# A change to a kernel

A Trainium2 kernel in raw Bass. Each change is traced through the code before it is run; then its result is given, and at the end why.

## The inputs

The reference program's inputs, by name, type and shape:

~~~text
x: float32 [4, 512, 512]
ctx_2048: float32 [4, 512, 512]
L0_ffn_attn_norm_w: float32 [512]
L0_ffn_q_w: float32 [2048, 512]
L0_ffn_k_w: float32 [512, 512]
L0_ffn_v_w: float32 [512, 512]
L0_ffn_o_w: float32 [512, 2048]
L0_ffn_q_norm_w: float32 [128]
L0_ffn_k_norm_w: float32 [128]
L0_ffn_ffn_norm_w: float32 [512]
L0_ffn_gate_w: float32 [8, 512]
L0_ffn_wg: float32 [8, 352, 512]
L0_ffn_wu: float32 [8, 352, 512]
L0_ffn_wd: float32 [8, 512, 352]
~~~

## The kernel

This version passes the check below. Parts that the changes do not touch are left out, as marked.

~~~python
import concourse.bass as bass
from concourse import mybir
from contextlib import ExitStack
F32 = mybir.dt.float32
F32R = mybir.dt.float32r
BF16 = mybir.dt.bfloat16
U32 = mybir.dt.uint32
I32 = mybir.dt.int32
ALU = mybir.AluOpType
ACT = mybir.ActivationFunctionType
AX = mybir.AxisListType
B, S, D = 4, 512, 512
P = 128
NT = B * S // P
TT = S // P
KC = D // P
HD = 128
HQ, HKV = 16, 4
G = HQ // HKV
E, I = 8, 352
# ... lines 21 to 28 left out
class Steps:
    def __init__(self, engine, sem, base=0):
        self.engine, self.sem, self.base, self.n = engine, sem, base, 0
    def done(self, ins):
        self.n += 1
        ins.then_inc(self.sem, 1)
    def wait(self):
        self.engine.wait_ge(self.sem, self.base + self.n)
    def chain(self, ins):
        self.done(ins)
        self.wait()
def wait_apart(engine, passed, sem, value):
    engine.wait_ge(sem, value)
    engine.sem_inc(passed, 1)
# ... lines 43 to 45 left out
    for _ in range(3):
# ... lines 47 to 56 left out
        hT_dram = nc.dram_tensor("hT_scratch", (B, P, 2 * KC * S), F32, kind="Internal").ap()
# ... lines 58 to 60 left out
            tokT = [moe.enter_context(nc.sbuf_tensor(f"tokT_{n}", [P, KC, B * S], F32R)) for n in ("hi", "lo")]
# ... lines 62 to 64 left out
def quant_projection(nc, x, ctxT, w_attn, ident_d, acc, ident, identb, x1_dram, hT_dram):
    with ExitStack() as ctx:
        def sb(name, shape, dt=F32):
            return ctx.enter_context(nc.sbuf_tensor(name, shape, dt))
        def sem(name):
            return ctx.enter_context(nc.semaphore(name))
# ... lines 71 to 96 left out
        hT = [sb(f"hT_{n}", [P, KC, S], F32R) for n in ("hi", "lo")]
# ... lines 98 to 100 left out
        const_in, ctx_in, x_in = sem("const_in"), [sem(f"ctx_in{i}") for i in range(B)], [sem(f"x_in{i}") for i in range(B)]
        identb_ready, ctx_colmax, ctx_max = sem("identb_ready"), sem("ctx_colmax"), sem("ctx_max")
        passed = sem("passed1")
# ... lines 104 to 164 left out
        def _(pe):
# ... lines 166 to 189 left out
        def _(dve):
            pre = Steps(dve, dve_step)
# ... lines 192 to 206 left out
            with dve.Fori(0, B) as b:
# ... lines 208 to 249 left out
                wait_apart(dve, passed, part_used, TT * KC * (b + 1))
# ... lines 251 to 259 left out
                nc.vector.tensor_scalar(var[:, :], var[:, :], 1e-6, None, ALU.add).then_inc(x1_ready, 1)
                dve.wait_ge(x1_ready, b + 1)
                rsqrt(nc, own.chain, rstd[:, :], var[:, :], t1[:, :], t2[:, :])
                for t in range(TT):
                    nc.vector.tensor_scalar(hn[:, t, :], acc[:, bass.ds(b * TT + t, 1), :].rearrange("p a d -> p (a d)"),
                                            rstd[:, t:t + 1], None, ALU.mult).then_inc(hn_ready, 1)
                for t in range(TT):
                    dve.wait_ge(hi_ready, TT * b + t + 1)
                    for k in range(KC):
                        last = nc.vector.scalar_tensor_tensor(hT[1][:, k, t * P:(t + 1) * P], trh[t % 2][:, k * P:(k + 1) * P],
                                                              wcol[:, k:k + 1], hT[0][:, k, t * P:(t + 1) * P].bitcast(F32),
                                                              ALU.mult, ALU.subtract)
# ... lines 272 to 278 stand in the diff
            return ctx.enter_context(nc.sbuf_tensor(name, shape, dt))
        def sem(name):
            return ctx.enter_context(nc.semaphore(name))
        CH = 512
        NCH, RING, QKV = 10, 5, 6
        R = G * HD + HD
        KEYS = [(q + 1) * P for q in range(TT)]
# ... lines 286 to 304 stand in the diff
        n1, n2 = sb("n1", [P, TT * (G + 1)]), sb("n2", [P, TT * (G + 1)])
        scale = [sb(f"scale{i}", [P, TT, G]) for i in range(2)]
        nscale = [sb(f"nscale{i}", [P, TT, G]) for i in range(2)]
        top, bias = sb("top", [P, G * TT]), sb("bias", [P, G * TT])
# ... lines 309 to 328 stand in the diff
        def wkv(i, k):
# ... lines 330 to 339 stand in the diff
            sp.dma_start(prob[0][:, 1024:1024 + P], mask_d).then_inc(const_in, 16)
            for s in range(QKV):
# ... lines 342 to 399 stand in the diff
                    pe.wait_ge(kv_rotated, FREE[kv_rotated] + TT * j + t)
# ... lines 401 to 411 stand in the diff
                if i == 0:
                    pe.wait_ge(k_ready, j + 1)
                pe.wait_ge(qk_lo, FREE[qk_lo] + (G + 1) * j + i)
                at = G * HD if i == 0 else (i - 1) * HD
# ... lines 416 to 588 stand in the diff
                n, at, heads, name = (bank[1][:, 0:HD], G * HD, 1, "k") if kv else (bank[0][:, :], 0, G, "q")
                src = n.rearrange("p (h d) -> p h d", h=heads)
                if kv:
                    dve.wait_ge(kv_squared, FREE[kv_squared] + TT * j + t + 1)
                else:
                    dve.wait_ge(q_squared, FREE[q_squared] + TT * j + t + 1)
                    dve.wait_ge(rope_added, FREE[rope_added] + TT * j + t - 1)
                o = r[:, t, at:at + heads * HD].rearrange("p (h d) -> p h d", h=heads)
                o2 = rot[t % 2][:, at:at + heads * HD].rearrange("p (h d) -> p h d", h=heads)
                H = HD // 2
                c, s = tab[name, "c"][:, t, :], tab[name, "s"][:, t, :]
                nc.vector.tensor_tensor(o, src, c.unsqueeze(1).broadcast_to([P, heads, HD]), ALU.mult)
                nc.vector.tensor_tensor(o2[:, :, 0:H], src[:, :, H:HD], s[:, 0:H].unsqueeze(1).broadcast_to([P, heads, H]), ALU.mult)
                last = nc.vector.tensor_tensor(o2[:, :, H:HD], src[:, :, 0:H], s[:, H:HD].unsqueeze(1).broadcast_to([P, heads, H]), ALU.mult)
                if not kv:
                    last.then_inc(q_rotated, 1)
            def rest_kv(j, b, t):
# ... lines 606 to 715 stand in the diff
            return ctx.enter_context(nc.sbuf_tensor(name, shape, dt))
        def sem(name):
            return ctx.enter_context(nc.semaphore(name))
        x1 = sb("x1", [P, NT, D])
        wcol = sb("wcol2", [P, KC])
        gate = sb("gate", [P, KC, P])
        gs = [sb(f"gate_{n}", [P, KC, P], F32R) for n in ("hi", "lo")]
# ... lines 723 to 730 left out
        prob, chosen, rank = sb("rprob", [P, NT, E]), sb("chosen", [P, NT, E]), sb("rank", [P, NT, E])
# ... lines 732 to 735 left out
        const_in, x1_in = sem("rconst_in"), sem("x1_in")
        squares, hn_ready, tr_done, tok_hi, tok_lo = sem("squares"), sem("rhn_ready"), sem("rtr_done"), sem("tok_hi"), sem("tok_lo")
        gate_split, logit_done, lt_ready, lt_tr, logit_ready = (sem(n) for n in ("gate_split", "logit_done", "lt_ready", "lt_tr", "logit_ready"))
        shifted, exped, x1_added, own_sem = sem("shifted"), sem("exped"), sem("x1_added"), sem("rown")
        block = ctx.enter_context(nc.Block())
        @block.sync
        def _(sp):
# ... lines 743 to 747 left out
        def _(pool):
# ... lines 749 to 755 left out
        def _(act):
            act.wait_ge(const_in, 48)
            with act.Fori(0, B) as b:
                for t in range(TT):
                    last = nc.scalar.activation(junk[:, :], acc[:, bass.ds(b * TT + t, 1), :].rearrange("p a d -> p (a d)"), ACT.Square,
                                                accum_out=ms[:, t:t + 1])
                    last.then_inc(squares, 1)
                    act.wait_ge(squares, TT * b + t + 1)
                for t in range(TT):
                    act.wait_ge(tr_done, TT * b + t + 1)
                    for k in range(KC):
                        last = nc.scalar.activation(tokT[0][:, k, bass.ds(b * S + t * P, P)], tr[t % 2][:, k * P:(k + 1) * P], ACT.Copy,
                                                    scale=wcol[:, k:k + 1])
# ... lines 769 to 774 left out
        def _(pe):
# ... lines 776 to 795 left out
        def _(dve):
            pre = Steps(dve, own_sem)
# ... lines 798 to 842 left out
CW = 768
NCW = 6
def experts(nc, wexp, acc, tokT, combine, out):
    with ExitStack() as ctx:
        def sb(name, shape, dt=F32):
            return ctx.enter_context(nc.sbuf_tensor(name, shape, dt))
        def sem(name):
            return ctx.enter_context(nc.semaphore(name))
        stage = [sb(f"wstage{i}", [P, CW]) for i in range(2)]
        w = [[sb(f"we{i}_{n}", [P, NCW * CW], F32R) for n in ("hi", "lo")] for i in range(2)]
        gated = [sb(f"gated{i}", [P, S]) for i in range(2)]
        h = [[sb(f"h{i}_{n}", [P, IC, S], F32R) for n in ("hi", "lo")] for i in range(2)]
        bank = [ctx.enter_context(nc.psum_tensor(f"ebank{i}", [P, S], F32)) for i in range(8)]
        DOWN = 4
        stage_in = [sem(f"wstage_in{i}") for i in range(2)]
        passed = sem("passed3")
        w_hi, w_split, up_done, silu_done, gate_done = sem("we_hi"), sem("we_split"), sem("up_done"), sem("silu_done"), sem("gate_done")
        h_hi, h_lo, down_done, added, stored = sem("h_hi"), sem("h_lo"), sem("down_done"), sem("added"), sem("stored")
        FREE = {w_split: 2, gate_done: 2, h_lo: 2, down_done: 17, added: 4}
# ... lines 862 to 870 left out
        def _(sp):
# ... lines 872 to 881 left out
        def _(pool):
            with pool.Fori(0, E // 2) as g:
                for i in range(2 * NCW):
# ... lines 885 to 888 left out
                    sl = slice(c * CW, (c + 1) * CW)
# ... lines 890 to 893 left out
        def _(pe):
# ... lines 895 to 927 left out
        def _(act):
# ... lines 929 to 940 left out
        def _(dve):
            def add(g, n, t):
# ... lines 943 to 947 left out
            for s in (w_split, gate_done, h_lo, added):
                dve.sem_inc(s, FREE[s])
            with dve.Fori(0, E // 2) as g:
                for n in range(STEPS):
                    for c, downs in enumerate(((0,), (1, 2), (3,))):
# ... lines 953 to 955 left out
                        nc.vector.tensor_tensor(o[:, :], bank[2 * (k0 % 2) + 1][:, :], o[:, :], ALU.mult).then_inc(gate_done, 1)
                        dve.wait_ge(h_hi, IC * STEPS * g + k0 + 1)
                        nc.vector.tensor_tensor(h[n % 2][1][:, c, :], o[:, :], h[n % 2][0][:, c, :].bitcast(F32), ALU.subtract).then_inc(h_lo, 1)
# ... lines 959 to 963 left out
def kernel(x, ctx_2048, L0_ffn_attn_norm_w, L0_ffn_q_w, L0_ffn_k_w, L0_ffn_v_w, L0_ffn_o_w, L0_ffn_q_norm_w, L0_ffn_k_norm_w,
           L0_ffn_ffn_norm_w, L0_ffn_gate_w, L0_ffn_wg, L0_ffn_wu, L0_ffn_wd):
    import numpy as np
    import concourse.bacc as bacc
    from concourse.bass_utils import run_bass_kernel_spmd
    f = np.float32
    qT = np.asarray(L0_ffn_q_w).reshape(HKV, G * HD, D).transpose(0, 2, 1)
# ... lines 971 to 981 stand in the diff
        padded[:, :, :I] = np.asarray(a).transpose(0, 2, 1)
        padded = padded.reshape(E, KC, P, IP).transpose(0, 2, 1, 3).reshape(E, P, 2, CW)
        wexp[:, 2 * n:2 * n + 2] = padded.transpose(0, 2, 1, 3)
    padded = np.zeros((E, IP, D), f)
    padded[:, :I] = np.asarray(L0_ffn_wd).transpose(0, 2, 1)
    padded = padded.reshape(E, IC, P, D).transpose(0, 2, 1, 3).reshape(E, P, 2, CW)
    wexp[:, 4:6] = padded.transpose(0, 2, 1, 3)
# ... lines 989 to 993 left out
    mask = np.where(np.arange(P)[None, :] > np.arange(P)[:, None], f(-1e30), f(0.0)).astype(f)
# ... lines 995 to 1007 left out
~~~

## The check

Each version is built for the chip and then run in the instruction-level simulator with its race detector on. The run must end, and the outputs must be finite and agree with the reference within bounds. A version can fail by a data race, a semaphore race, a deadlock, NaN or inf, wrong values, a read of memory that it has not written, or a refusal by the build. The simulator fills memory that was never written with NaN and refuses most reads of bytes that still belong to an earlier tile. The race detector takes semaphore waits and drains, with what follows from them, as order. Queue order serves between TensorE's matmuls and transposes, except in the row-tile case below; on another engine it does not order a compute instruction's write after an earlier compute instruction's read, whatever the distance. It also counts as data races, when nothing orders them, two engines on one PSUM bank and 32-partition quadrant, reads included; two matmuls from different row tiles of one tiling mode into one bank and quadrant; and two Pool instructions in which different Q7 cores both read or both write the same 16 partitions, the cores being counted from each operand's start partition. A wait on an engine's compute instruction covers its earlier compute instructions. Most reads of SBUF or PSUM bytes last written under another tensor's name are refused, padding included.

## Change 1, to the kernel above

~~~diff
--- before.py
+++ after.py
@@ -272,7 +272,10 @@
                     last.then_inc(lo_ready, 1)
                 assert own.n == per_batch, own.n
 LOOP1_STEPS = 75
-ATTN_STEPS = 120
+FILL = {(0, 1): [("q", 0)], (0, 2): [("kv", 0)], (0, 3): [("q", 1)],
+        (1, 1): [("kv", 1)], (1, 2): [("q", 2)], (1, 3): [("kv", 2), ("o", 0)],
+        (2, 1): [("q", 3)], (2, 2): [("kv", 3)], (2, 3): [("o", 1)], (2, 4): [("n", 0)],
+        (3, 1): [("o", 2)], (3, 2): [("t", 0)], (3, 3): [("o", 3), ("t", 1), ("t", 2), ("t", 3)], (3, 4): [("t", 4)]}
 def attention(nc, wqkvo, qn, kn, cos, sin, mask_d, acc, ident, identb, hT_dram):
     with ExitStack() as ctx:
         def sb(name, shape, dt=F32):
@@ -286,19 +289,18 @@
         P_AT = [sum(KEYS[:q]) for q in range(TT)]
         QS = [S - j * P for j in range(TT)]
         PT_AT = [sum(QS[:j]) for j in range(TT)]
-        hT = [sb(f"hTb{i}", [P, 2, KC, S], F32R) for i in range(2)]
+        hT = sb("hTb", [P, 2, KC, S], F32R)
         stage = [sb(f"stage{i}", [P, CH]) for i in range(RING)]
         w = [sb(f"w_{n}", [P, NCH * CH], F32R) for n in ("hi", "lo")]
         tab = {(n, f): sb(f"tab_{n}_{f}", [P, TT, HD]) for n in "qk" for f in "cs"}
-        sq = sb("sq", [P, R])
         rot = [sb(f"rot{i}", [P, R]) for i in range(2)]
         r = sb("r", [P, TT, R])
         qT = [sb(f"qT_{n}", [P, G, S], F32R) for n in ("hi", "lo")]
-        kT = [sb(f"kT_{n}", [P, S], F32R) for n in ("hi", "lo")]
+        kT = [[sb(f"kT{i}_{n}", [P, S], F32R) for n in ("hi", "lo")] for i in range(2)]
         v = [[sb(f"v{i}_{n}", [P, TT, HD], F32R) for n in ("hi", "lo")] for i in range(2)]
         prob = [sb(f"prob{i}", [P, sum(KEYS)]) for i in range(2)]
         pT = [sb(f"pT_{n}", [P, sum(QS)], F32R) for n in ("hi", "lo")]
-        aT = [sb(f"aT_{n}", [P, G, S], F32R) for n in ("hi", "lo")]
+        aT = [[sb(f"aT{i}_{n}", [P, G, S], F32R) for n in ("hi", "lo")] for i in range(2)]
         mask = sb("mask", [P, P], BF16)
         ssum = sb("ssum", [P, TT, G + 1])
         rn = sb("rn", [P, TT, G + 1])
@@ -309,20 +311,19 @@
         total, rtotal = sb("total", [P, G * TT]), sb("rtotal", [P, G * TT])
         bank = [ctx.enter_context(nc.psum_tensor(f"bank{i}", [P, S], F32)) for i in range(8)]
         TR, SC, PT, PV = 2, 3, 5, 7
-        const_in, passed, maskf_ready = sem("const_in2"), sem("passed2"), sem("maskf_ready")
-        ht_in = [sem(f"ht_in{i}") for i in range(2)]
+        const_in, ht_in, mask_ready = sem("const_in2"), sem("ht_in"), sem("mask_ready")
         stage_in = [sem(f"stage_in{i}") for i in range(RING)]
         w_hi, w_split = sem("w_hi"), sem("w_split")
         projq, projkv = sem("projq"), sem("projkv")
-        q_squared, kv_squared, ssum_ready = sem("q_squared"), sem("kv_squared"), sem("ssum_ready")
+        q_squared, kv_squared = sem("q_squared"), sem("kv_squared")
         q_rotated, kv_rotated, rope_added, k_ready = sem("q_rotated"), sem("kv_rotated"), sem("rope_added"), sem("k_ready")
         qk_tr, qk_hi, qk_lo = sem("qk_tr"), sem("qk_hi"), sem("qk_lo")
         scored, biased, exp_done, inverted, prob_ready = sem("scored"), sem("biased"), sem("exp_done"), sem("inverted"), sem("prob_ready")
         pt_tr, pt_hi, pt_lo, pv_step = sem("pt_tr"), sem("pt_hi"), sem("pt_lo"), sem("pv_step")
         at_hi, at_lo, o_done, o_added = sem("at_hi"), sem("at_lo"), sem("o_done"), sem("o_added")
         dve_own = sem("dve_own")
-        FREE = {exp_done: 2, pt_lo: 2, pv_step: 4, at_lo: 1, o_added: 1, o_done: 1, projkv: 1, q_rotated: 1, q_squared: 1,
-                kv_rotated: 1, kv_squared: 1, ssum_ready: 1, rope_added: 2, qk_lo: 1}
+        FREE = {exp_done: 2, pt_lo: 2, pv_step: 4, at_lo: 1, o_added: 8, o_done: 5, projkv: 1, projq: 1, q_rotated: 1,
+                q_squared: 1, kv_rotated: 1, kv_squared: 1, rope_added: 2, qk_lo: 1}
         block = ctx.enter_context(nc.Block())
         def wq(i, k):
             return w[i][:, k * CH:(k + 1) * CH]
@@ -330,10 +331,27 @@
             return w[i][:, G * CH + k * 2 * HD:G * CH + (k + 1) * 2 * HD]
         def wo(i, h):
             return w[i][:, (QKV + h) * CH:(QKV + h + 1) * CH]
+        def batches(engine, attend):
+            attend(0, 0, True, False)
+            with engine.Fori(0, HKV - 1) as g:
+                for b in range(1, B):
+                    attend(g, b, False, False)
+                attend(g + 1, 0, False, False)
+            for b in range(1, B):
+                attend(HKV - 1, b, False, b == B - 1)
+        def fill(h, place, handlers, first, last):
+            for kind, i in FILL.get((h, place), ()):
+                if kind in handlers and not (first and kind == "o") and not (last and kind != "o"):
+                    handlers[kind](i)
         @block.sync
         def _(sp):
             def load(g, c, slot):
-                sp.dma_start(stage[slot][:, :], wqkvo[bass.ds(g, 1), c, :, :].rearrange("g p n -> (g p) n")).then_inc(stage_in[slot], 16)
+                src = wqkvo[g, c, :, :] if isinstance(g, int) else wqkvo[bass.ds(g, 1), c, :, :].rearrange("g p n -> (g p) n")
+                sp.dma_start(stage[slot][:, :], src).then_inc(stage_in[slot], 16)
+            def load_group(g, chunks):
+                for i in chunks:
+                    sp.wait_ge(w_split, NCH * g + QKV + i - RING + 1)
+                    load(g if i < NCH - QKV else g + 1, (QKV + i) % NCH, (QKV + i) % RING)
             for i, (norm, table) in enumerate(((qn, cos), (kn, sin))):
                 sp.dma_start(prob[i][:, 0:HD], norm.rearrange("(a d) -> a d", a=1).broadcast_to([P, HD])).then_inc(const_in, 16)
                 sp.dma_start(prob[i][:, 256:256 + TT * HD // 2], table).then_inc(const_in, 16)
@@ -342,58 +360,43 @@
                 if s >= RING:
                     sp.wait_ge(w_split, s - RING + 1)
                 load(0, s, s % RING)
-            with sp.Fori(0, HKV) as g:
-                for i in range(NCH):
-                    c = (QKV + i) % NCH
-                    sp.wait_ge(w_split, NCH * g + QKV + i - RING + 1)
-                    load(g if i < NCH - QKV else g + 1, c, (QKV + i) % RING)
-            sp.wait_ge(w_split, NCH * HKV + QKV)
+            with sp.Fori(0, HKV - 1) as g:
+                load_group(g, range(NCH))
+            load_group(HKV - 1, range(NCH - QKV))
+            sp.wait_ge(w_split, NCH * HKV)
         @block.gpsimd
         def _(pool):
-            def split(seq, c, slot, nth):
-                wait_apart(pool, passed, stage_in[slot], 16 * nth)
-                nc.gpsimd.tensor_copy(w[0][:, c * CH:(c + 1) * CH], stage[slot][:, :]).then_inc(w_hi, 1)
-                pool.wait_ge(w_hi, seq + 1)
-                nc.gpsimd.tensor_tensor(w[1][:, c * CH:(c + 1) * CH], stage[slot][:, :], w[0][:, c * CH:(c + 1) * CH].bitcast(F32),
-                                        ALU.subtract).then_inc(w_split, 1)
             def add_rope(j, t):
                 pool.wait_ge(kv_rotated, FREE[kv_rotated] + TT * j + t + 1)
                 nc.gpsimd.tensor_tensor(r[:, t, :], r[:, t, :], rot[t % 2][:, :], ALU.add).then_inc(rope_added, 1)
-            def normalise(it, h, q):
-                wait_apart(pool, passed, inverted, 16 * it + 4 * h + q + 1)
-                p = prob[h % 2][:, P_AT[q]:P_AT[q] + KEYS[q]]
-                nc.gpsimd.tensor_scalar(p, p, rtotal[:, 4 * h + q:4 * h + q + 1], None, ALU.mult).then_inc(prob_ready, 1)
+            def split_lo(s, c):
+                pool.wait_ge(w_hi, s + 1)
+                sl = slice(c * CH, (c + 1) * CH)
+                nc.gpsimd.tensor_tensor(w[1][:, sl], stage[c % RING][:, :], w[0][:, sl].bitcast(F32),
+                                        ALU.subtract).then_inc(w_split, 1)
+            def attend(g, b, first, last):
+                it = 4 * g + b
+                for h in range(G):
+                    for place in (1, 2, 3):
+                        fill(h, place, {"kv": lambda t: add_rope(it + 1, t)}, first, last)
+                if b == 0:
+                    for c in range(QKV, NCH):
+                        split_lo(NCH * g + c, c)
+                if b == 2 and not (isinstance(g, int) and g == HKV - 1):
+                    for c in range(QKV):
+                        split_lo(NCH * (g + 1) + c, c)
             pool.sem_inc(rope_added, FREE[rope_added])
-            for s in range(QKV):
-                split(s, s, s % RING, s // RING + 1)
-            with pool.Fori(0, HKV) as g:
-                for t in range(TT):
-                    add_rope(4 * g, t)
-                pool.wait_ge(o_done, FREE[o_done] + 4 * TT * g)
-                for i in range(NCH - QKV):
-                    s = QKV + i
-                    split(NCH * g + s, s, s % RING, 2 * g + s // RING + 1)
-                for b in range(B):
-                    it = 4 * g + b
-                    if b == B - 1:
-                        pool.wait_ge(projkv, FREE[projkv] + 4 * TT * (g + 1))
-                    for h in range(G):
-                        for q in range(3):
-                            normalise(it, h, q)
-                        if b < B - 1:
-                            add_rope(it + 1, h)
-                        normalise(it, h, 3)
-                        if b == B - 1:
-                            for c in (2 * h, 2 * h + 1):
-                                if c < QKV:
-                                    s = NCH + c
-                                    split(NCH * g + s, c, s % RING, 2 * g + s // RING + 1)
+            for c in range(QKV):
+                split_lo(c, c)
+            for t in range(TT):
+                add_rope(0, t)
+            batches(pool, attend)
         @block.tensor
         def _(pe):
             def project(g, b, t, kv):
                 j = 4 * g + b
                 if t == 0 and not kv:
-                    pe.wait_ge(ht_in[b % 2], 16 * (2 * g + b // 2 + 1))
+                    pe.wait_ge(ht_in, 16 * (j + 1))
                 if b == 0 and t == 0:
                     pe.wait_ge(w_split, NCH * g + (QKV if kv else G))
                 if kv:
@@ -401,11 +404,13 @@
                 else:
                     pe.wait_ge(q_rotated, FREE[q_rotated] + TT * j + t)
                 if t == 0:
-                    pe.wait_ge(o_added, FREE[o_added] + (TT * j if b == 0 else TT * (j - 1)))
+                    pe.wait_ge(o_added, TT * j)
+                if t == 3 and not kv:
+                    pe.wait_ge(o_added, (TT * j + 1))
                 o = bank[1][:, 0:2 * HD] if kv else bank[0][:, :]
                 for k in range(KC):
                     for n, (a, c) in enumerate(SPLITS):
-                        last = nc.tensor.matmul(o, hT[b % 2][:, a, k, t * P:(t + 1) * P], wkv(c, k) if kv else wq(c, k),
+                        last = nc.tensor.matmul(o, hT[:, a, k, t * P:(t + 1) * P], wkv(c, k) if kv else wq(c, k),
                                                 start=(k == 0 and n == 0), stop=(k == KC - 1 and n == 2))
                 last.then_inc(projkv if kv else projq, 1)
             def transpose_qk(j, i):
@@ -416,173 +421,181 @@
                 for t in range(TT):
                     last = nc.tensor.transpose(bank[TR][:, t * P:(t + 1) * P], r[:, t, at:at + HD], ident[:, :])
                 last.then_inc(qk_tr, 1)
-            def score(it, h, q):
+            def score(it, b, h, q):
                 if q == 0:
                     pe.wait_ge(qk_lo, FREE[qk_lo] + (G + 1) * it + h + 2)
                 pe.wait_ge(exp_done, FREE[exp_done] + 16 * it + 4 * h + q - 1)
                 o = bank[SC + q % 2]
                 for n, (a, c) in enumerate(SPLITS):
-                    nc.tensor.matmul(o[:, 0:KEYS[q]], qT[a][:, h, q * P:(q + 1) * P], kT[c][:, 0:KEYS[q]], start=(n == 0), stop=False)
+                    nc.tensor.matmul(o[:, 0:KEYS[q]], qT[a][:, h, q * P:(q + 1) * P], kT[b % 2][c][:, 0:KEYS[q]], start=(n == 0), stop=False)
                 nc.tensor.matmul(o[:, q * P:(q + 1) * P], identb[:, :], mask[:, :], start=False, stop=True).then_inc(scored, 1)
-            def transpose_p(it, h, j):
+            def transpose_p(s, h, j):
                 if j == 0:
-                    pe.wait_ge(prob_ready, 16 * it + 4 * h + TT)
-                pe.wait_ge(pt_lo, FREE[pt_lo] + 16 * it + 4 * h + j - 1)
+                    pe.wait_ge(prob_ready, 4 * s + TT)
+                pe.wait_ge(pt_lo, FREE[pt_lo] + 4 * s + j - 1)
                 for q in range(j, TT):
                     last = nc.tensor.transpose(bank[PT + j % 2][:, (q - j) * P:(q - j + 1) * P],
                                                prob[h % 2][:, P_AT[q] + j * P:P_AT[q] + (j + 1) * P], ident[:, :])
                 last.then_inc(pt_tr, 1)
-            def values(it, b, h, j):
+            def values(s, b, h, j):
                 if h == 0 and j == 0:
-                    pe.wait_ge(kv_rotated, FREE[kv_rotated] + TT * (it + 1))
+                    pe.wait_ge(kv_rotated, FREE[kv_rotated] + s + TT)
                 if j == 0:
-                    pe.wait_ge(at_lo, FREE[at_lo] + G * it + h)
-                pe.wait_ge(pt_lo, FREE[pt_lo] + 16 * it + 4 * h + j + 1)
+                    pe.wait_ge(at_lo, FREE[at_lo] + s)
+                pe.wait_ge(pt_lo, FREE[pt_lo] + 4 * s + j + 1)
                 for n, (a, c) in enumerate(SPLITS):
                     last = nc.tensor.matmul(bank[PV][:, j * P:S], v[b % 2][a][:, j, :], pT[c][:, PT_AT[j]:PT_AT[j] + QS[j]],
                                             start=(j == 0 and n == 0), stop=(j == TT - 1 and n == 2))
                 last.then_inc(pv_step, 1)
-            def output(g, b, t):
-                it = 4 * g + b
+            def output(g, b, t, projected):
+                o = 4 * g + b
                 if t == 0:
                     pe.wait_ge(w_split, NCH * (g + 1))
-                    pe.wait_ge(at_lo, FREE[at_lo] + G * (it + 1))
-                if t < 2 and b < B - 1:
-                    if t == 0:
-                        pe.wait_ge(q_rotated, FREE[q_rotated] + TT * (it + 2))
-                    else:
-                        pe.wait_ge(kv_rotated, FREE[kv_rotated] + TT * (it + 2))
-                pe.wait_ge(o_added, FREE[o_added] + TT * it + max(t - 1, 0))
+                    pe.wait_ge(at_lo, FREE[at_lo] + G * (o + 1))
+                if projected and t == 0:
+                    pe.wait_ge(q_rotated, FREE[q_rotated] + TT * (o + 2) + 3)
+                if projected and t == 1:
+                    pe.wait_ge(kv_rotated, FREE[kv_rotated] + TT * (o + 2) + 4)
+                if projected and t == 2:
+                    pe.wait_ge(q_rotated, FREE[q_rotated] + TT * (o + 2) + 4)
+                pe.wait_ge(o_added, FREE[o_added] + TT * o + max(t - 1, 0))
                 for h in range(G):
                     for n, (a, c) in enumerate(SPLITS):
-                        last = nc.tensor.matmul(bank[t % 2][:, :], aT[a][:, h, t * P:(t + 1) * P], wo(c, h),
+                        last = nc.tensor.matmul(bank[t % 2][:, :], aT[b % 2][a][:, h, t * P:(t + 1) * P], wo(c, h),
                                                 start=(h == 0 and n == 0), stop=(h == G - 1 and n == 2))
                 last.then_inc(o_done, 1)
+            def attend(g, b, first, last):
+                it = 4 * g + b
+                gn, bn = (g, b + 1) if b < B - 1 else (g + 1, 0)
+                gp, bp = (g, b - 1) if b else (g - 1, B - 1)
+                work = {"q": lambda t: project(gn, bn, t, False), "kv": lambda t: project(gn, bn, t, True),
+                        "o": lambda t: output(gp, bp, t, not last), "t": lambda i: transpose_qk(it + 1, i)}
+                for h in range(G):
+                    s, hp = G * it + h - 1, (h - 1) % G
+                    bv = b if h else b - 1
+                    before = not (first and h == 0)
+                    score(it, b, h, 0)
+                    score(it, b, h, 1)
+                    fill(h, 1, work, first, last)
+                    if before:
+                        transpose_p(s, hp, 0)
+                        transpose_p(s, hp, 1)
+                    score(it, b, h, 2)
+                    fill(h, 2, work, first, last)
+                    if before:
+                        values(s, bv, hp, 0)
+                        transpose_p(s, hp, 2)
+                        values(s, bv, hp, 1)
+                        transpose_p(s, hp, 3)
+                    score(it, b, h, 3)
+                    fill(h, 3, work, first, last)
+                    if before:
+                        values(s, bv, hp, 2)
+                        values(s, bv, hp, 3)
+                    fill(h, 4, work, first, last)
             pe.sem_inc(projkv, FREE[projkv])
+            pe.sem_inc(projq, FREE[projq])
             pe.sem_inc(o_done, FREE[o_done])
             pe.sem_inc(pv_step, FREE[pv_step])
-            pe.wait_ge(maskf_ready, 1)
-            with pe.Fori(0, HKV) as g:
-                for t in range(TT):
-                    project(g, 0, t, False)
-                    project(g, 0, t, True)
-                for i in range(G + 1):
-                    transpose_qk(4 * g, i)
-                for b in range(B):
-                    it, more = 4 * g + b, b < B - 1
-                    for h in range(G):
-                        score(it, h, 0)
-                        score(it, h, 1)
-                        if h:
-                            transpose_p(it, h - 1, 0)
-                            transpose_p(it, h - 1, 1)
-                        if more:
-                            project(g, b + 1, h, False)
-                        score(it, h, 2)
-                        if h:
-                            values(it, b, h - 1, 0)
-                            transpose_p(it, h - 1, 2)
-                            values(it, b, h - 1, 1)
-                            transpose_p(it, h - 1, 3)
-                        score(it, h, 3)
-                        if more:
-                            project(g, b + 1, h, True)
-                        if h:
-                            values(it, b, h - 1, 2)
-                            values(it, b, h - 1, 3)
-                    h = G - 1
-                    transpose_p(it, h, 0)
-                    transpose_p(it, h, 1)
-                    if more:
-                        transpose_qk(it + 1, 0)
-                    values(it, b, h, 0)
-                    transpose_p(it, h, 2)
-                    values(it, b, h, 1)
-                    transpose_p(it, h, 3)
-                    if more:
-                        transpose_qk(it + 1, 1)
-                    values(it, b, h, 2)
-                    values(it, b, h, 3)
-                    for t in range(TT):
-                        if more and t < G - 1:
-                            transpose_qk(it + 1, 2 + t)
-                        output(g, b, t)
+            pe.wait_ge(mask_ready, 1)
+            for t in range(TT):
+                project(0, 0, t, False)
+                project(0, 0, t, True)
+            for i in range(G + 1):
+                transpose_qk(0, i)
+            batches(pe, attend)
+            s = HQ * B - 1
+            for j in range(TT):
+                transpose_p(s, G - 1, j)
+                if j:
+                    values(s, B - 1, G - 1, j - 1)
+            values(s, B - 1, G - 1, TT - 1)
+            for t in range(TT):
+                output(HKV - 1, B - 1, t, False)
         @block.scalar
         def _(act):
-            def load_hT(bn, slot):
-                act.dma_start(hT[slot][:, :, :, :].rearrange("p a k n -> p (a k n)").bitcast(F32), hT_dram[bn]).then_inc(ht_in[slot], 16)
+            def load_hT(j, bn):
+                act.dma_start(hT[:, :, :, :].rearrange("p a k n -> p (a k n)").bitcast(F32), hT_dram[bn]).then_inc(ht_in, 16)
+            def split_hi(s, c, nth):
+                act.wait_ge(stage_in[c % RING], 16 * nth)
+                nc.scalar.activation(w[0][:, c * CH:(c + 1) * CH], stage[c % RING][:, :], ACT.Copy).then_inc(w_hi, 1)
             def square_q(j, t):
-                act.wait_ge(projq, TT * j + t + 1)
-                act.wait_ge(ssum_ready, FREE[ssum_ready] + TT * j + t)
-                nc.scalar.activation(sq[:, 0:G * HD], bank[0][:, :], ACT.Square).then_inc(q_squared, 1)
-            def square_kv(j, b, t):
+                act.wait_ge(projq, FREE[projq] + TT * j + t + 1)
+                act.wait_ge(rope_added, FREE[rope_added] + TT * j + t - 1)
+                for h in range(G):
+                    last = nc.scalar.activation(rot[t % 2][:, h * HD:(h + 1) * HD], bank[0][:, h * HD:(h + 1) * HD], ACT.Square,
+                                                accum_out=ssum[:, t, h:h + 1])
+                last.then_inc(q_squared, 1)
+            def square_kv(j, b, t, more):
                 act.wait_ge(projkv, FREE[projkv] + TT * j + t + 1)
                 nc.scalar.activation(v[b % 2][0][:, t, :], bank[1][:, HD:2 * HD], ACT.Copy)
-                nc.scalar.activation(sq[:, G * HD:R], bank[1][:, 0:HD], ACT.Square).then_inc(kv_squared, 1)
-                if t == TT - 1:
-                    load_hT((b + 2) % B, b % 2)
+                nc.scalar.activation(rot[t % 2][:, G * HD:R], bank[1][:, 0:HD], ACT.Square, accum_out=ssum[:, t, G:G + 1]).then_inc(kv_squared, 1)
+                if t == TT - 1 and more:
+                    load_hT(j + 1, (b + 1) % B)
             def exponentials(it, b, h, q):
                 act.wait_ge(biased, 16 * it + 4 * h + q + 1)
                 nc.scalar.activation(prob[h % 2][:, P_AT[q]:P_AT[q] + KEYS[q]], bank[SC + q % 2][:, 0:KEYS[q]], ACT.Exp,
                                      bias=bias[:, 4 * h + q:4 * h + q + 1], scale=scale[b % 2][:, q, h:h + 1],
                                      accum_out=total[:, 4 * h + q:4 * h + q + 1]).then_inc(exp_done, 1)
-            def hi_p(it, h, j):
-                act.wait_ge(pt_tr, 16 * it + 4 * h + j + 1)
-                act.wait_ge(pv_step, FREE[pv_step] + 16 * it + 4 * h + j - 3)
+            def hi_p(s, j):
+                act.wait_ge(pt_tr, 4 * s + j + 1)
+                act.wait_ge(pv_step, FREE[pv_step] + 4 * s + j - 3)
                 nc.scalar.activation(pT[0][:, PT_AT[j]:PT_AT[j] + QS[j]], bank[PT + j % 2][:, 0:QS[j]], ACT.Copy).then_inc(pt_hi, 1)
-            def hi_attn(it, h):
-                act.wait_ge(pv_step, FREE[pv_step] + 16 * it + 4 * h + 4)
+            def hi_attn(s, b, h):
+                act.wait_ge(pv_step, FREE[pv_step] + 4 * s + 4)
                 if h == 0:
-                    act.wait_ge(o_done, FREE[o_done] + TT * it)
-                nc.scalar.activation(aT[0][:, h, :], bank[PV][:, :], ACT.Copy).then_inc(at_hi, 1)
-            def hi_qk(j, i):
+                    act.wait_ge(o_done, FREE[o_done] + s - TT)
+                nc.scalar.activation(aT[b % 2][0][:, h, :], bank[PV][:, :], ACT.Copy).then_inc(at_hi, 1)
+            def hi_qk(j, bn, i):
                 act.wait_ge(qk_tr, (G + 1) * j + i + 1)
-                o = kT[0][:, :] if i == 0 else qT[0][:, i - 1, :]
+                o = kT[bn % 2][0][:, :] if i == 0 else qT[0][:, i - 1, :]
                 nc.scalar.activation(o, bank[TR][:, :], ACT.Copy).then_inc(qk_hi, 1)
+            def attend(g, b, first, last):
+                it, bn = 4 * g + b, (b + 1) % B
+                final = isinstance(g, int) and g == HKV - 1
+                work = {"q": lambda t: square_q(it + 1, t), "kv": lambda t: square_kv(it + 1, bn, t, not (final and b == 2)),
+                        "t": lambda i: hi_qk(it + 1, bn, i)}
+                for h in range(G):
+                    s, hp = G * it + h - 1, (h - 1) % G
+                    before = not (first and h == 0)
+                    exponentials(it, b, h, 0)
+                    exponentials(it, b, h, 1)
+                    fill(h, 1, work, first, last)
+                    if before:
+                        hi_p(s, 0)
+                        hi_p(s, 1)
+                    exponentials(it, b, h, 2)
+                    fill(h, 2, work, first, last)
+                    if before:
+                        hi_p(s, 2)
+                        hi_p(s, 3)
+                    exponentials(it, b, h, 3)
+                    fill(h, 3, work, first, last)
+                    if before:
+                        hi_attn(s, b if h else b - 1, hp)
+                    fill(h, 4, work, first, last)
+                if b == 0:
+                    act.wait_ge(o_done, FREE[o_done] + 4 * TT * g)
+                    for c in range(QKV, NCH):
+                        split_hi(NCH * g + c, c, 2 * g + c // RING + 1)
+                if b == 2 and not final:
+                    act.wait_ge(projkv, FREE[projkv] + 4 * TT * (g + 1))
+                    for c in range(QKV):
+                        split_hi(NCH * (g + 1) + c, c, 2 * (g + 1) + c // RING + 1)
             for s in (exp_done, q_squared, kv_squared):
                 act.sem_inc(s, FREE[s])
             load_hT(0, 0)
-            load_hT(1, 1)
-            with act.Fori(0, HKV) as g:
-                for t in range(TT):
-                    square_q(4 * g, t)
-                    square_kv(4 * g, 0, t)
-                for i in range(G + 1):
-                    hi_qk(4 * g, i)
-                for b in range(B):
-                    it, more = 4 * g + b, b < B - 1
-                    for h in range(G):
-                        exponentials(it, b, h, 0)
-                        exponentials(it, b, h, 1)
-                        if h:
-                            hi_p(it, h - 1, 0)
-                            hi_p(it, h - 1, 1)
-                        if more:
-                            square_q(it + 1, h)
-                        exponentials(it, b, h, 2)
-                        if h:
-                            hi_p(it, h - 1, 2)
-                            hi_p(it, h - 1, 3)
-                        exponentials(it, b, h, 3)
-                        if more:
-                            square_kv(it + 1, b + 1, h)
-                        if h:
-                            hi_attn(it, h - 1)
-                    h = G - 1
-                    hi_p(it, h, 0)
-                    hi_p(it, h, 1)
-                    if more:
-                        hi_qk(it + 1, 0)
-                    hi_p(it, h, 2)
-                    hi_p(it, h, 3)
-                    if more:
-                        hi_qk(it + 1, 1)
-                    hi_attn(it, h)
-                    if more:
-                        for i in range(2, G + 1):
-                            hi_qk(it + 1, i)
-            for slot in range(2):
-                act.wait_ge(ht_in[slot], 16 * (2 * HKV + 1))
+            for c in range(QKV):
+                split_hi(c, c, c // RING + 1)
+            for t in range(TT):
+                square_q(0, t)
+                square_kv(0, 0, t, True)
+            for i in range(G + 1):
+                hi_qk(0, 0, i)
+            batches(act, attend)
+            for j in range(TT):
+                hi_p(HQ * B - 1, j)
+            hi_attn(HQ * B - 1, B - 1, G - 1)
         @block.vector
         def _(dve):
             def rotate(j, t, kv):
@@ -606,110 +619,107 @@
                 rotate(j, t, True)
                 nc.vector.tensor_tensor(v[b % 2][1][:, t, :], bank[1][:, HD:2 * HD], v[b % 2][0][:, t, :].bitcast(F32),
                                         ALU.subtract).then_inc(kv_rotated, 1)
-                nc.vector.tensor_reduce(ssum[:, t, :], sq[:, :].rearrange("p (h d) -> p h d", d=HD), AX.X, ALU.add).then_inc(ssum_ready, 1)
             def finish_norms(j, b, own):
-                dve.wait_ge(ssum_ready, FREE[ssum_ready] + TT * (j + 1))
                 flat = ssum[:, :, :].rearrange("p t h -> p (t h)")
                 own.chain(nc.vector.tensor_scalar(flat, flat, 1.0 / HD, 1e-6, ALU.mult, ALU.add))
                 rsqrt(nc, own.chain, rn[:, :, :].rearrange("p t h -> p (t h)"), flat, n1[:, :], n2[:, :])
-                own.done(nc.vector.tensor_scalar(scale[b % 2][:, :, :], rn[:, :, 0:G], HD ** -0.5, None, ALU.mult))
-                own.done(nc.vector.tensor_scalar(nscale[b % 2][:, :, :], rn[:, :, 0:G], -HD ** -0.5, None, ALU.mult))
                 dve.wait_ge(rope_added, FREE[rope_added] + TT * (j + 1))
                 k = r[:, :, G * HD:R]
                 nc.vector.tensor_tensor(k, k, rn[:, :, G:G + 1].broadcast_to([P, TT, HD]), ALU.mult).then_inc(k_ready, 1)
+                own.done(nc.vector.tensor_scalar(scale[b % 2][:, :, :], rn[:, :, 0:G], HD ** -0.5, None, ALU.mult))
+                own.chain(nc.vector.tensor_scalar(nscale[b % 2][:, :, :], rn[:, :, 0:G], -HD ** -0.5, None, ALU.mult))
             def maxima(it, b, h, q, own):
                 n = 4 * h + q
                 dve.wait_ge(scored, 16 * it + n + 1)
-                if n == 0:
-                    own.wait()
                 own.chain(nc.vector.tensor_reduce(top[:, n:n + 1], bank[SC + q % 2][:, 0:KEYS[q]], AX.X, ALU.max))
                 nc.vector.tensor_tensor(bias[:, n:n + 1], top[:, n:n + 1], nscale[b % 2][:, q, h:h + 1], ALU.mult).then_inc(biased, 1)
-            def invert(it, h, q):
-                n = 4 * h + q
-                dve.wait_ge(exp_done, FREE[exp_done] + 16 * it + n + 1)
-                nc.vector.reciprocal(rtotal[:, n:n + 1], total[:, n:n + 1]).then_inc(inverted, 1)
-            def lo_p(it, h, j):
-                dve.wait_ge(pt_hi, 16 * it + 4 * h + j + 1)
+            def normalise(it, h, qs):
+                for q in qs:
+                    n = 4 * h + q
+                    dve.wait_ge(exp_done, FREE[exp_done] + 16 * it + n + 1)
+                    nc.vector.reciprocal(rtotal[:, n:n + 1], total[:, n:n + 1]).then_inc(inverted, 1)
+                for q in qs:
+                    n = 4 * h + q
+                    dve.wait_ge(inverted, 16 * it + n + 1)
+                    p = prob[h % 2][:, P_AT[q]:P_AT[q] + KEYS[q]]
+                    nc.vector.tensor_scalar(p, p, rtotal[:, n:n + 1], None, ALU.mult).then_inc(prob_ready, 1)
+            def lo_p(s, j):
+                dve.wait_ge(pt_hi, 4 * s + j + 1)
                 sl = slice(PT_AT[j], PT_AT[j] + QS[j])
                 nc.vector.tensor_tensor(pT[1][:, sl], bank[PT + j % 2][:, 0:QS[j]], pT[0][:, sl].bitcast(F32), ALU.subtract).then_inc(pt_lo, 1)
-            def lo_attn(it, h):
-                dve.wait_ge(at_hi, G * it + h + 1)
-                nc.vector.tensor_tensor(aT[1][:, h, :], bank[PV][:, :], aT[0][:, h, :].bitcast(F32), ALU.subtract).then_inc(at_lo, 1)
-            def lo_qk(j, i):
+            def lo_attn(s, b, h):
+                dve.wait_ge(at_hi, s + 1)
+                nc.vector.tensor_tensor(aT[b % 2][1][:, h, :], bank[PV][:, :], aT[b % 2][0][:, h, :].bitcast(F32), ALU.subtract).then_inc(at_lo, 1)
+            def lo_qk(j, bn, i):
                 dve.wait_ge(qk_hi, (G + 1) * j + i + 1)
-                hi, lo = (kT[0][:, :], kT[1][:, :]) if i == 0 else (qT[0][:, i - 1, :], qT[1][:, i - 1, :])
+                hi, lo = (kT[bn % 2][0][:, :], kT[bn % 2][1][:, :]) if i == 0 else (qT[0][:, i - 1, :], qT[1][:, i - 1, :])
                 nc.vector.tensor_tensor(lo, bank[TR][:, :], hi.bitcast(F32), ALU.subtract).then_inc(qk_lo, 1)
-            def add_output(it, b, t):
-                dve.wait_ge(o_done, FREE[o_done] + TT * it + t + 1)
+            def add_output(o, b, t):
+                dve.wait_ge(o_done, FREE[o_done] + TT * o + t + 1)
                 a = acc[:, b * TT + t, :]
                 nc.vector.tensor_tensor(a, bank[t % 2][:, :], a, ALU.add).then_inc(o_added, 1)
-            for s in (pt_lo, at_lo, o_added, q_rotated, kv_rotated, ssum_ready, qk_lo):
+            def attend(g, b, first, last):
+                it, bn = 4 * g + b, (b + 1) % B
+                own = Steps(dve, dve_own, pre.n + NORM_STEPS + (NORM_STEPS + 4 * G) * it)
+                work = {"q": lambda t: rotate(it + 1, t, False), "kv": lambda t: rest_kv(it + 1, bn, t),
+                        "o": lambda t: add_output(it - 1, (b - 1) % B, t), "t": lambda i: lo_qk(it + 1, bn, i),
+                        "n": lambda _: finish_norms(it + 1, bn, own)}
+                for h in range(G):
+                    s, hp = G * it + h - 1, (h - 1) % G
+                    before = not (first and h == 0)
+                    maxima(it, b, h, 0, own)
+                    maxima(it, b, h, 1, own)
+                    normalise(it, h, (0, 1))
+                    fill(h, 1, work, first, last)
+                    if before:
+                        lo_p(s, 0)
+                        lo_p(s, 1)
+                    maxima(it, b, h, 2, own)
+                    fill(h, 2, work, first, last)
+                    normalise(it, h, (2,))
+                    if before:
+                        lo_p(s, 2)
+                        lo_p(s, 3)
+                    maxima(it, b, h, 3, own)
+                    fill(h, 3, work, first, last)
+                    normalise(it, h, (3,))
+                    if before:
+                        lo_attn(s, b if h else b - 1, hp)
+                    fill(h, 4, work, first, last)
+                assert own.n == 4 * G + (0 if last else NORM_STEPS), own.n
+            for s in (pt_lo, at_lo, o_added, q_rotated, kv_rotated, qk_lo):
                 dve.sem_inc(s, FREE[s])
             pre = Steps(dve, dve_own)
-            if True:
-                H = HD // 2
-                wrow = {n: prob[i][:, 0:HD] for i, n in enumerate("qk")}
-                cs_t, sn_t = prob[0][:, 256:256 + TT * H], prob[1][:, 256:256 + TT * H]
-                maskf = prob[0][:, 1024:1024 + P]
-                dve.wait_ge(const_in, 16 * 5)
-                nc.vector.tensor_copy(mask[:, :], maskf).then_inc(maskf_ready, 1)
-                for n in "qk":
-                    for t in range(TT):
-                        c, s = cs_t[:, t * H:(t + 1) * H], sn_t[:, t * H:(t + 1) * H]
-                        for a in range(2):
-                            own_w, other_w = wrow[n][:, a * H:(a + 1) * H], wrow[n][:, (1 - a) * H:(2 - a) * H]
-                            pre.done(nc.vector.tensor_tensor(tab[n, "c"][:, t, a * H:(a + 1) * H], c, own_w, ALU.mult))
-                            pre.done(nc.vector.scalar_tensor_tensor(tab[n, "s"][:, t, a * H:(a + 1) * H], s, 1.0 if a else -1.0, other_w,
-                                                                    ALU.mult, ALU.mult))
-                pre.wait()
-            with dve.Fori(0, HKV) as g:
-                own = Steps(dve, dve_own, pre.n + g * ATTN_STEPS)
-                for t in range(TT):
-                    rotate(4 * g, t, False)
-                    rest_kv(4 * g, 0, t)
-                finish_norms(4 * g, 0, own)
-                for i in range(G + 1):
-                    lo_qk(4 * g, i)
-                for b in range(B):
-                    it, more = 4 * g + b, b < B - 1
-                    for h in range(G):
-                        maxima(it, b, h, 0, own)
-                        maxima(it, b, h, 1, own)
-                        if h:
-                            lo_p(it, h - 1, 0)
-                            lo_p(it, h - 1, 1)
-                        invert(it, h, 0)
-                        invert(it, h, 1)
-                        if more:
-                            rotate(it + 1, h, False)
-                        maxima(it, b, h, 2, own)
-                        if h:
-                            lo_p(it, h - 1, 2)
-                            lo_p(it, h - 1, 3)
-                        invert(it, h, 2)
-                        maxima(it, b, h, 3, own)
-                        if more:
-                            rest_kv(it + 1, b + 1, h)
-                        invert(it, h, 3)
-                        if h:
-                            lo_attn(it, h - 1)
-                    h = G - 1
-                    if more:
-                        finish_norms(it + 1, b + 1, own)
-                    lo_p(it, h, 0)
-                    lo_p(it, h, 1)
-                    if more:
-                        lo_qk(it + 1, 0)
-                    lo_p(it, h, 2)
-                    lo_p(it, h, 3)
-                    if more:
-                        lo_qk(it + 1, 1)
-                    lo_attn(it, h)
-                    for t in range(TT):
-                        if more and t < G - 1:
-                            lo_qk(it + 1, 2 + t)
-                        add_output(it, b, t)
-                assert own.n == ATTN_STEPS, own.n
+            H = HD // 2
+            wrow = {n: prob[i][:, 0:HD] for i, n in enumerate("qk")}
+            cs_t, sn_t = prob[0][:, 256:256 + TT * H], prob[1][:, 256:256 + TT * H]
+            dve.wait_ge(const_in, 16 * 5)
+            nc.vector.tensor_copy(mask[:, :], prob[0][:, 1024:1024 + P]).then_inc(mask_ready, 1)
+            for n in "qk":
+                for t in range(TT):
+                    c, s = cs_t[:, t * H:(t + 1) * H], sn_t[:, t * H:(t + 1) * H]
+                    for a in range(2):
+                        own_w, other_w = wrow[n][:, a * H:(a + 1) * H], wrow[n][:, (1 - a) * H:(2 - a) * H]
+                        pre.done(nc.vector.tensor_tensor(tab[n, "c"][:, t, a * H:(a + 1) * H], c, own_w, ALU.mult))
+                        pre.done(nc.vector.scalar_tensor_tensor(tab[n, "s"][:, t, a * H:(a + 1) * H], s, 1.0 if a else -1.0, other_w,
+                                                                ALU.mult, ALU.mult))
+            pre.wait()
+            for t in range(TT):
+                rotate(0, t, False)
+                rest_kv(0, 0, t)
+            norms0 = Steps(dve, dve_own, pre.n)
+            finish_norms(0, 0, norms0)
+            assert norms0.n == NORM_STEPS, norms0.n
+            for i in range(G + 1):
+                lo_qk(0, 0, i)
+            batches(dve, attend)
+            s = HQ * B - 1
+            for j in range(TT):
+                lo_p(s, j)
+            lo_attn(s, B - 1, G - 1)
+            for t in range(TT):
+                add_output(HKV * B - 1, B - 1, t)
+NORM_STEPS = 14
 def router(nc, w_ffn, gateT, ranklow_d, acc, ident, tokT, combine, x1_dram):
     with ExitStack() as ctx:
         def sb(name, shape, dt=F32):
@@ -971,11 +981,11 @@
     kT = np.asarray(L0_ffn_k_w).reshape(HKV, HD, D).transpose(0, 2, 1)
     vT = np.asarray(L0_ffn_v_w).reshape(HKV, HD, D).transpose(0, 2, 1)
     oT = np.asarray(L0_ffn_o_w).T.reshape(HKV, G, HD, D)
-    wqkvo = np.zeros((HKV + 1, 10, P, 512), f)
-    wqkvo[:HKV, 0:4] = qT.reshape(HKV, KC, P, 512)
+    wqkvo = np.zeros((HKV, 10, P, 512), f)
+    wqkvo[:, 0:4] = qT.reshape(HKV, KC, P, 512)
     kv = np.concatenate([kT, vT], axis=2).reshape(HKV, 2, 2, P, 2 * HD)
-    wqkvo[:HKV, 4:6] = kv.transpose(0, 1, 3, 2, 4).reshape(HKV, 2, P, 512)
-    wqkvo[:HKV, 6:10] = oT
+    wqkvo[:, 4:6] = kv.transpose(0, 1, 3, 2, 4).reshape(HKV, 2, P, 512)
+    wqkvo[:, 6:10] = oT
     wexp = np.zeros((E, NCW, P, CW), f)
     for n, a in enumerate((L0_ffn_wg, L0_ffn_wu)):
         padded = np.zeros((E, D, IP), f)
~~~

### Trace

1. The hunks in order.
 - The constants: `ATTN_STEPS` goes; `FILL` places "q", "kv", "o", "n", "t" work at (head, place).
 - Buffers: `hT` one copy, `sq` gone, `kT` and `aT` doubled, `v` still two.
 - Semaphores: one `ht_in`; `ssum_ready` and `passed` gone; `FREE` gets `o_added: 8`, `o_done: 5`, `projq: 1`.
 - Helpers: `batches` and `fill`. SP: loads stop at the last real chunk.
 - Pool: adds rope and does the low split only.
 - PE: head 3 of a batch is finished in the next batch; outputs of `it-1` run inside `it`; banks 0 and 1 are shared.
 - ACT: high split, squares into `rot` with `accum_out` into `ssum`, deferred `hi_p` and `hi_attn`.
 - DVE: normalises `prob`, same deferral, `NORM_STEPS` 14.
 - Host: `wqkvo` shrinks to HKV groups.

2. Space, bytes per partition. hT 16384, stage 10240, w 40960, tab 8192, rot 5120, r 10240, qT 16384, kT 8192, v 8192, prob 10240, pT 10240, aT 32768: 177152. mask 256, the small tiles 832: 178240. The outer `acc`, if [P, 16, 512] F32, adds 32768, ident 512, identb 256: 211776. The Trainium skill's SBUF page leaves about 208 KiB, 212992. About 1216 bytes remain; the growth is 1536. The outer allocations are left out, so this is tight but shows no refusal.

3. Step counts. The old `ATTN_STEPS` 120 equals 4 * (14 + 16). The new base is `pre.n + 14 + 30 * it`, and each non-last batch takes 16 maxima and 14 norm steps. They agree, and `finish_norms` still ends in a chain, so `nscale` is complete before `maxima`.

4. Weight ring. `load_group` waits 10g + i + 2 for chunk 10g + 6 + i, whose slot's earlier chunk is 10g + 1 + i: released. ACT's `nth` is 2g + c//5 + 1, matching s//5 + 1. For g=2 the loop reads group 3 at most, inside the smaller `wqkvo`. The final wait is 40 and 40 chunks are split. O weights are rewritten after `o_done` of 5 + 16g, which is every output of group g-1; the last four of those are issued in batch 4g before ACT's wait. QKV weights wait for `projkv` of 16(g+1). Closed.

5. hT. Load j+1 follows `projkv` for t=3 of j on ACT, and PE had waited `ht_in` for 16(j+1) before. The last load is j=15, issued at j=14; `more` is false for j=15. Closed.

6. Can the squares trample `rot`? `square_q(j, t)` waits `rope_added` for 2 + 4j + t - 1, so the addition of t-2 is over; `rotate` then waits `q_squared` before it writes. `square_kv` sits behind `square_q` of the same t on ACT. `ssum` is written for t=3 before (2, 4), where "n" reads it behind `q_squared` and `kv_squared`. Closed.

7. Banks 0 and 1. PE order in a middle batch: q0 kv0 q1 kv1 q2 kv2 o0 q3 kv3 o1 o2 t0 o3. o0 waits `q_rotated` for 4(o+2)+3, which is q2. q3 waits `o_added` 4j+1 = 8 + 4(it-1) + 1, which is o0. o1 waits kv3, o2 waits q3, and o3 waits for o1's addition. q0 waits `o_added` 4j, all outputs of it-2. In batch 0 the 8 free counts cover j=1, which asks for 5. Closed.

8. aT. `hi_attn` for head 0 of `it` waits `o_done` 5 + 4it - 4: outputs up to it-2 are over, and the buffer alternates. Each `values` step waits `at_lo` for FREE + s, so PV is free. Closed.

9. kT and qT. `t0` writes `kT[bn % 2]`, the other copy from the one batch `it` scores. Head i-1 of qT is written after PE's transposes, which follow that head's scores; t4 stands at (3, 4), after `score(it, b, 3, 3)`. Closed.

10. v. This has two copies and no new one, while head 3 of each batch is now deferred by a batch. Does a projection overwrite what the deferred head still reads? Take attend with it=1, b=1, h=0. Here s=3, hp=3 and bv=0, so PE runs `values(3, 0, 3, 0)` and reads `v[b % 2][a][:, j, :]` with b=0, j=0: `v[0][..][:, 0, :]`.
 `FILL[(0, 2)]` is `("kv", 0)`. PE: `project(g, 2, 0, True)` for j=2. ACT: `square_kv(2, 2, 0, ...)`, whose first write is `nc.scalar.activation(v[b % 2][0][:, t, :], bank[1][:, HD:2 * HD], ACT.Copy)` with b=2, t=0: `v[0][0][:, 0, :]`. These are the same bytes.

11. What orders them? PE order at h=0: score 0, score 1, q0, transposes 0 and 1, score 2, `fill(h, 2, ...)` with kv0, then `values(s, bv, hp, 0)`. ACT waits only `projkv` for 1 + 8 + 1, the projection issued before the values matmul. Its earlier `pv_step` waits in `hi_p(3, 0)` and `hi_p(3, 1)` ask for 4 + 12 - 3 = 13 and 14, that is real counts 9 and 10, the steps of s=2. None covers s=3, j=0, whose count is real 13.
 In the other direction PE waits `at_lo` 1 + 3 and `pt_lo` 2 + 12 + 1. The DVE work behind the latter, `lo_p(3, 0)`, comes before DVE's "kv" fill and needs only `pt_hi`. The `kv_rotated` wait in `values` applies only when h is 0, and hp is 3. So the ACT write and the PE read are unordered either way.
 DVE's write of `v[0][1][:, 0, :]` in `rest_kv(2, 2, 0)` waits `kv_squared` and has the same gap.

12. Tiles 1 to 3 are safe: `kv1` is projected at (1, 1), after all four deferred values steps on PE, and ACT waits for that projection. Only tile 0 is exposed, in every batch from it=1 up to it=14. Before the change all values of a batch were issued inside it, and kv wrote the other copy.

13. Can the run stop before that? In batch 0 score 2 needs exponential 0, which ACT issues first; ACT's q0 needs PE's q0, issued before score 2; DVE rotates q0 after `normalise(0, 1)`, whose exponentials precede ACT's q0. PE's kv1 needs kv0 rotated, issued earlier. No cycle appears.

14. Ranking: the v tile 0 conflict is present on every schedule as a missing order, in the second batch of attention. Stale or new values might also spoil the output, but the detector meets the pair first. The tight space sum is only a possible rival. The forecast is a data race on `v[0][0][:, 0, :]` between `square_kv` (ACT) and the deferred `values` (PE).

Verdict before the run: it fails with a data race (chance of passing: 4 in 100).

### Result

The version failed with a data race.

~~~text
RaceCondition: Single-core race (core 0)
WRITE(v0_hi) without proper synchronization with prior op READ(v0_hi) which is PE instruction #599, but this WRITE is only synchronized with PE instructions through #597.
Prior Instruction I-1796 :  PE Matmult out=[dt.float32@bank7_set:[[512, 128], [1, 512]]] in=[dt.float32r@pT_lo_set:[[1280, 128], [1, 512]], dt.float32r@v0_hi_set:[[512, 128], [1, 128]]] start_tensor_calc=False stop_tensor_calc=False tile_size=(128, 128) tile_position=(0, 0) 
Current Instruction I-5297 : ACT Activation wait:S[projkv]>=R[Activation_tmp_5266] out=[dt.float32r@v0_hi_set:[[512, 128], [1, 128]]] in=[dt.float32@bank1_set+128:[[512, 128], [1, 128]], 0, 1, 0] func=ActivationFunctionType.Copy 
~~~

## Trying a fix

Steps 10 and 11 found this: PE #599 is a `values` matmul on `v0_hi` tile 0, and ACT's I-5297, waiting on `projkv`, knows PE only through #597. The projection must follow that read; moving `("kv", 0)` orders ACT and DVE together.

~~~diff
--- before.py
+++ after.py
@@ -273,5 +273,5 @@
                 assert own.n == per_batch, own.n
 LOOP1_STEPS = 75
-FILL = {(0, 1): [("q", 0)], (0, 2): [("kv", 0)], (0, 3): [("q", 1)],
+FILL = {(0, 1): [("q", 0)], (0, 3): [("kv", 0), ("q", 1)],
         (1, 1): [("kv", 1)], (1, 2): [("q", 2)], (1, 3): [("kv", 2), ("o", 0)],
         (2, 1): [("q", 3)], (2, 2): [("kv", 3)], (2, 3): [("o", 1)], (2, 4): [("n", 0)],
~~~

At (0, 3) PE has issued deferred `values` 0 and 1, so ACT's `projkv` wait covers the tile 0 reads; DVE follows through `kv_squared`. Tiles 1 to 3 were already ordered. The projection order q0, kv0, q1 and every count stay, and no space is added. Score 3 and exponential 3 precede the moved work on their engines, so no cycle appears. A second fault hidden behind the race remains the main risk; a pass is likely. Chance of passing: 86 in 100.

The patched version passed the check.

The run confirms that the patched version passes; it was not run on a chip. The patch cures the fault: ACT waits for a projection issued after both the hi and lo reads of tile 0, and DVE's write follows. It gives up issuing kv0 before the deferred `values` 0 and 1, transposes 2 and 3, and score 3, and ACT and DVE take their kv0 work correspondingly later; nothing else of the change is lost. No other printed place needs mending.

## Why change 1 failed

The rule is the check's: a wait on an engine's compute instruction covers that instruction and its earlier compute instructions, not later ones. Before the change all `values` of a batch were issued inside it, and "kv" wrote the other copy of `v`. The Trainium skill's overview says engines are unsynchronised, so a chip could read new values for the old batch (not run).

The trace in hindsight. The forecast was right. Steps 10 and 11 decided it: the same tile, and a `projkv` wait met by the projection before `values`.

Step 8 is false in "Each `values` step waits `at_lo`": the wait stands under `if j == 0`, asking 1 + s; steps 1 to 3 are ordered behind it by PE issue order. PV's closure survives. Step 3 is false in "still ends in a chain": in the old `finish_norms` the last step counted in `own` was `own.done` on `nscale`, with the multiply of `k` after it, and `maxima` held the `own.wait()` at n == 0. The change moved that wait into the new `own.chain`, so the step's conclusion holds.

The result names no build refusal, so step 2's space doubt is settled: the version was built and simulated. Step 2 rested on left-out outer allocations, and step 3 on the unprinted `rsqrt` count, supported by 120 = 4 * (14 + 16).

To carry over. When work of one batch is deferred into the next, recount the copies of every buffer it reads. Where a copy is reused, check that the next writer's wait covers the deferred reads: it must follow, directly or through other waits, from the last of those reads or from a later compute instruction or drain of their engine, not from one issued before them.
